# A change to a kernel

A Trainium2 kernel in Tile for eight cores. Each change is traced through the code before it is run; then its result is given, and at the end why.

## The inputs

From the reference program:

~~~python
kernel_name = 'mk_macaron_d1_jaxref_r4_e87e2b'
~~~

The reference program's inputs, by name, type and shape, before any split over the cores:

~~~text
L0_attn_x: bfloat16 [16, 512, 256]
L0_attn_Wq: bfloat16 [256, 1024]
L0_attn_bq: bfloat16 [1024]
L0_attn_Wkv: bfloat16 [256, 2048]
L0_attn_bkv: bfloat16 [2048]
L0_attn_Wo: bfloat16 [1024, 256]
L0_attn_bo: bfloat16 [256]
L0_ffn_slot_query: bfloat16 [1, 16, 256]
L0_ffn_d_Wq: bfloat16 [256, 256]
L0_ffn_d_Wk: bfloat16 [256, 256]
L0_ffn_d_Wv: bfloat16 [256, 256]
L0_ffn_d_Wo: bfloat16 [256, 256]
L0_ffn_d_bq: bfloat16 [256]
L0_ffn_d_bk: bfloat16 [256]
L0_ffn_d_bv: bfloat16 [256]
L0_ffn_d_bo: bfloat16 [256]
L0_ffn_c_Wq: bfloat16 [256, 256]
L0_ffn_c_Wk: bfloat16 [256, 256]
L0_ffn_c_Wv: bfloat16 [256, 256]
L0_ffn_c_Wo: bfloat16 [256, 256]
L0_ffn_c_bq: bfloat16 [256]
L0_ffn_c_bk: bfloat16 [256]
L0_ffn_c_bv: bfloat16 [256]
L0_ffn_c_bo: bfloat16 [256]
L0_ffn_e_ln_g: bfloat16 [16, 256]
L0_ffn_e_ln_b: bfloat16 [16, 256]
L0_ffn_e_W1: bfloat16 [16, 256, 1024]
L0_ffn_e_b1: bfloat16 [16, 1024]
L0_ffn_e_Wg: bfloat16 [16, 256, 1024]
L0_ffn_e_bg: bfloat16 [16, 1024]
L0_ffn_e_W2: bfloat16 [16, 1024, 256]
L0_ffn_e_b2: bfloat16 [16, 256]
~~~

## The kernel

This version passes the check below. Parts that the changes do not touch are left out, as marked.

~~~python
import contextlib
import numpy as np
import ml_dtypes
import concourse.bass as bass
from concourse import mybir
from concourse.replica_groups import get_cc_xor_peer_info
F32 = mybir.dt.float32
BF16 = mybir.dt.bfloat16
F16 = mybir.dt.float16
ACT = mybir.ActivationFunctionType
ALU = mybir.AluOpType
AX = mybir.AxisListType
GROUPS = [list(range(8))]
EXP_SET = "natural_log_exp_and_others"
ALL8 = ("core_a", "core_b", "hbm")
def input_shard_spec():
    spec = {"L0_attn_x": (ALL8, None, None)}
    for n, nd in (("ln_g", 2), ("ln_b", 2), ("W1", 3), ("b1", 2), ("Wg", 3), ("bg", 2), ("W2", 3), ("b2", 2)):
        spec["L0_ffn_e_" + n] = (ALL8,) + (None,) * (nd - 1)
    return spec
C_ID, C_NEG, C_BDM, C_SEL, C_FIRST = np.cumsum([0, 128, 128, 8, 16]).tolist()
C_BS, C_OBD, C_EX, C_CAUS, C_COS, C_SIN, C_END = np.cumsum([C_FIRST, 512, 128, 1024, 128, 512, 512]).tolist()
def _consts():
    p = np.arange(128)
    c = np.zeros((128, C_END), np.float32)
    c[:, C_ID:C_NEG] = np.eye(128)
    c[:, C_NEG:C_BDM] = -np.eye(128)
    c[:, C_BDM:C_SEL] = (p[:, None] // 16) == np.arange(8)[None, :]
    c[:, C_SEL:C_FIRST] = (p[:, None] % 16) == np.arange(16)[None, :]
    c[:, C_BS:C_OBD] = (p[:, None] == np.arange(512)[None, :] // 16) & (np.arange(512)[None, :] % 16 < 8)
    c[:, C_OBD:C_EX] = (p[:, None] // 16) == (p[None, :] // 16)
    c[:, C_CAUS:C_COS] = p[:, None] <= p[None, :]
    ang = (10000.0 ** (-2.0 * (p % 32) / 64.0))[:, None] * np.arange(512)[None, :]
    c[:, C_COS:C_SIN] = np.cos(ang)
    c[:, C_SIN:C_END] = np.where((p % 64) < 32, -1.0, 1.0)[:, None] * np.sin(ang)
    ex = c[:, C_EX:C_CAUS].reshape(128, 4, 2, 8, 16)
    for t in range(4):
        for i in range(2):
            for h in range(8):
                ex[t * 16 + 8 * i + h, t, i, h, :] = -1.0
    return c.astype(ml_dtypes.bfloat16)
class Bank:
    def __init__(self, tc):
        self.tc, self.first = tc, None
    def mm(self, out, lhsT, rhs, stop=False):
        nc = self.tc.nc
        i = nc.tensor.matmul(out, lhsT=lhsT, rhs=rhs, start=self.first is None, stop=stop, skip_group_check=True)
        if self.first is None:
            self.first = i
        else:
            self.tc.add_manual_dep(
                i.ins, self.first.ins.name,
                mybir.DependencyInfo(mybir.DependencyClass.NoSync, mybir.DependencyReason.DATA),
                reason="bank clear first",
            )
        return i
def kernel(tc, ins, outs):
    nc = tc.nc
    out = outs[0]
    I = {k[3:]: v.ap() if hasattr(v, "ap") and callable(v.ap) else v for k, v in ins.items()}
    consts_d = nc.inline_tensor(_consts(), name="consts")
    with tc.sbuf_pool(name="w", bufs=1) as W, tc.sbuf_pool(name="a", bufs=1) as A, \
            tc.sbuf_pool(name="tl", bufs=2) as TL, tc.sbuf_pool(name="t", bufs=1) as T, \
            tc.psum_pool(name="ps", bufs=2) as PS:
        def big():
            return PS.tile([128, 2, 512], F32, name="s", bufs=2)
        def otile():
            return PS.tile([128, 2, 512], F32, name="o", bufs=1)
        def gt(shape, dt=F32):
            return PS.tile(shape, dt, name="g", bufs=2)
        def bank():
            return Bank(tc)
        first = contextlib.ExitStack()
        HP = first.enter_context(tc.sbuf_pool(name="hp", bufs=1, reuse_waits="tile"))
        nc.scalar.preload_act_table_set(EXP_SET)
        x0 = [A.tile([128, 4, 256], BF16, name="x0_%d" % b) for b in range(2)]
        xd = I["attn_x"].rearrange("b (t p) d -> p b t d", p=128)
        cst = W.tile([128, C_END], BF16, name="cst")
        def load2(name, cols, eng, pool=W):
            t = pool.tile([128, 2, cols], BF16, name="w_" + name)
            eng.dma_start(out=t[:], in_=I[name].rearrange("(k p) n -> p k n", p=128))
            return t
        R_DQ, R_DV, R_DBO, R_N1 = 0, 2, 4, 6
        R_G, R_B, R_B2, R_CQ, R_CK, R_CV, R_BQ, R_BK, R_BV, R_N = (6 + np.cumsum([0, 4, 4, 4, 2, 2, 2, 8, 8, 8])).tolist()
        stg1 = A.tile([R_N1, 128], BF16, name="stg1")
        stg = A.tile([R_N - R_N1, 128], BF16, name="stg")
        cols = lambda nm: I[nm].rearrange("(r c) -> r c", c=128)
        ecols = lambda nm: I[nm].rearrange("e (r c) -> (e r) c", c=128)
        SY = nc.sync
        SY.dma_start(out=x0[0][:], in_=xd[:, 0])
        SY.dma_start(out=cst[:, 0:C_FIRST], in_=consts_d[:, 0:C_FIRST])
        dWk = load2("ffn_d_Wk", 256, SY, HP)
        slot = A.tile([16, 256], BF16, name="slot")
# ... lines 94 to 105 left out
        cWq = load2("ffn_c_Wq", 256, SY)
        eb = W.tile([32, 128], BF16, name="eb")
# ... lines 108 to 110 left out
        eW1 = W.tile([128, 2, 2, 1024], BF16, name="eW1")
        eWg = W.tile([128, 2, 2, 1024], BF16, name="eWg")
        eW2 = W.tile([128, 2, 8, 256], BF16, name="eW2")
        SY.dma_start(out=eW1[:], in_=I["ffn_e_W1"].rearrange("e (k p) f -> p e k f", p=128))
        SY.dma_start(out=eWg[:], in_=I["ffn_e_Wg"].rearrange("e (k p) f -> p e k f", p=128))
        cbo = A.tile([128, 256], BF16, name="cbo")
# ... lines 117 to 123 left out
        wqk = W.tile([128, 2, 2, 1024], BF16, name="wqk")
        SY.dma_start(out=wqk[:, 0], in_=I["attn_Wq"].rearrange("(k p) n -> p k n", p=128))
        SY.dma_start(out=wqk[:, 1], in_=wkv[:, :, 0:1024])
        aWv = W.tile([128, 2, 1024], BF16, name="aWv")
        SY.dma_start(out=aWv[:], in_=wkv[:, :, 1024:2048])
        aWo = W.tile([128, 8, 256], BF16, name="aWo")
        SY.dma_start(out=aWo[:], in_=I["attn_Wo"].rearrange("(k p) n -> p k n", p=128))
        abo = A.tile([1, 256], BF16, name="abo")
# ... lines 132 to 142 left out
        ident16 = W.tile([128, 128], F16, name="ident16")
        ident32 = W.tile([128, 128], F32, name="ident32")
        sel32 = W.tile([128, 16], F32, name="sel32")
# ... lines 146 to 148 left out
        epst = W.tile([128, 1], F32, name="epst")
        nc.vector.memset(epst[:], 1e-5)
        onet = W.tile([128, 1], F32, name="onet")
        nc.vector.memset(onet[:], 1.0)
        mean32 = W.tile([128, 128], F32, name="mean32")
        nc.vector.memset(mean32[:], 1.0 / 256.0)
        def split(pool, name, src, hp, eng=None, **kw):
            hi = pool.tile(list(src.shape), F16, name=name + "h", **kw)
            (eng or nc.vector.tensor_copy)(out=hi[:], in_=src)
            if not hp:
                return [hi]
            lo = pool.tile(list(src.shape), F16, name=name + "l", **kw)
            nc.vector.tensor_tensor(out=lo[:], in0=src, in1=hi[:], op=ALU.subtract)
            return [hi, lo]
        def terms(a, b):
            return [(x, y) for i, x in enumerate(a) for j, y in enumerate(b) if i + j < 2]
        def rstd_of(var_ap, n, name):
            ln = TL.tile([128, n], F32, name="ln" + name)
            p = var_ap.shape[0]
            nc.scalar.activation(out=ln[0:p], in_=var_ap, func=ACT.Ln, bias=epst[0:p, :])
            rs = TL.tile([128, n], F32, name="rs" + name)
            nc.scalar.activation(out=rs[0:p], in_=ln[0:p], func=ACT.Exp, scale=-0.5)
            return rs
        def layernorm_T(x, xnT, hp, pool=TL, ps=gt):
            dt = F32 if hp else xnT[0].dtype
            xn = pool.tile([128, 4, 256], dt, name="xn%d" % hp, bufs=1)
            def scale():
                st = TL.tile([128, 4, 6], F32, name="st")
                mv = TL.tile([128, 4, 2], F32, name="mv")
                for t in range(4):
                    nc.vector.bn_stats(out=st[:, t, :], in_=x[:, t, :])
                for t in range(4):
                    nc.vector.bn_aggr(out=mv[:, t, :], in_=st[:, t, :])
                rs = rstd_of(mv[:, :, 1], 4, "a")
                nb = TL.tile([128, 4], F32, name="nb")
                nc.vector.scalar_tensor_tensor(out=nb[:], in0=mv[:, :, 0], scalar=-1.0, in1=rs[:], op0=ALU.mult, op1=ALU.mult)
                for t in range(4):
                    if t % 2 == 0:
                        nc.scalar.activation(out=xn[:, t, :], in_=x[:, t, :], func=ACT.Identity,
                                             bias=nb[:, t:t + 1], scale=rs[:, t:t + 1])
                    else:
                        nc.vector.tensor_scalar(out=xn[:, t, :], in0=x[:, t, :], scalar1=rs[:, t:t + 1],
                                                scalar2=nb[:, t:t + 1], op0=ALU.mult, op1=ALU.add)
            def turn():
                idt = {F32: ident32, F16: ident16}.get(dt)
                idt = ident if idt is None else idt[:]
                if hp:
                    for k in range(2):
                        tp = ps([128, 512], F32)
                        for t in range(4):
                            nc.tensor.transpose(tp[:, t * 128:(t + 1) * 128], xn[:, t, k * 128:(k + 1) * 128], idt)
                        nc.scalar.copy(out=xnT[0][:, k, :], in_=tp[:])
                        nc.vector.tensor_tensor(out=xnT[1][:, k, :], in0=tp[:], in1=xnT[0][:, k, :], op=ALU.subtract)
                else:
                    for k, copy in enumerate((nc.vector.tensor_copy, nc.scalar.copy)):
                        tp = ps([128, 512], dt)
                        for t in range(4):
                            nc.tensor.transpose(tp[:, t * 128:(t + 1) * 128], xn[:, t, k * 128:(k + 1) * 128], idt)
                        copy(out=xnT[0][:, k, :], in_=tp[:])
            return [scale, turn]
        def exchange(dst, src):
            with tc.collective(replica_groups=GROUPS, shared_outs=[dst[:]], sems=1) as cc:
                (recv,) = cc.sems
                inc = cc.remote_dma_broadcast_einops(dst[:], src[:], remote_sem=recv, rearrange="R p S f -> S p R f")
                cc.wait_inc(recv, inc, acquire=[dst[:]])
        B2 = range(2)
        def first_attention(x, b, xnT, hp, pool, VdL, S, ps=gt):
            np_ = 2 if hp else 1
            dAp = dA[:np_]
            mx = T.tile([128, 2], F16, name="mx", bufs=2)
            PT = [(T, pool)[n].tile([128, 4, 256], F16, name="PT%d" % n, bufs=2) for n in range(np_)]
            U = T.tile([128, 2, 128], F32, name="U", bufs=2)
            attn = S["attn"] = T.tile([128, 2, 16], F32 if hp else F16, name="attn%d" % hp, bufs=2)
            def peak():
                for i in range(2):
                    sp = ps([128, 512])
                    for k in range(2):
                        nc.tensor.matmul(sp[:], lhsT=dA[0][:, k, i * 128:(i + 1) * 128], rhs=xnT[0][:, k, :],
                                         start=k == 0, stop=k == 1)
                    nc.vector.tensor_reduce(out=mx[:, i:i + 1], in_=sp[:], axis=AX.X, op=ALU.max)
# ... lines 229 to 243 left out
            def weigh():
                sb_ = big()
                for t2 in range(2):
# ... lines 247 to 257 left out
                    if hp:
                        P32 = pool.tile([128, 2, 256], F32, name="P32", bufs=2)
# ... lines 260 to 264 left out
            def mix():
                op = ps([128, 2, 129])
                rr = T.tile([128, 2], F32, name="rr", bufs=2)
# ... lines 268 to 281 left out
            def gather_heads():
                ap_ = ps([128, 2, 16])
                for i in range(2):
                    nc.tensor.matmul(ap_[:, i, :], lhsT=U[:, i, :], rhs=sel32[:], start=True, stop=True)
                for i in range(2):
                    nc.vector.tensor_scalar(out=attn[:, i, :], in0=ap_[:, i, :], scalar1=bias[:, R_DV + i:R_DV + i + 1],
                                            scalar2=None, op0=ALU.add)
            return layernorm_T(x, xnT, hp, pool, ps) + [peak, values, weigh, mix, gather_heads]
        def send_slots(S, hp, ps=gt):
            np_ = 2 if hp else 1
            attnT = split(T, "attnT", S["attn"][:], True) if hp else [S["attn"]]
            ops = ps([128, 2, 16])
            bk = bank()
            for k in range(2):
                for i in range(2):
                    for n in range(np_):
                        bk.mm(ops[:, k, :], dWo[:, i, k * 128:(k + 1) * 128], attnT[n][:, i, :], stop=i == 1 and n == np_ - 1)
            o_s = T.tile([128, 8, 4], F32, name="o_s", bufs=2)
            nc.vector.tensor_tensor(out=o_s[:].rearrange("p r (k e) -> p k r e", k=2),
                                    in0=ops[:].rearrange("p k (r e) -> p k r e", e=2),
                                    in1=dcT[:].rearrange("p r k e -> p k r e"), op=ALU.add)
            S["o_r"] = A.tile([128, 8, 4], F32, name="o_r", bufs=2)
            exchange(S["o_r"], o_s)
        def experts(S, hp, ps=gt):
# ... lines 306 to 308 left out
            def slot_norm():
                o_r = S["o_r"]
                orv = o_r[:].rearrange("p r (k e) -> p r k e", k=2)
                sq = T.tile([128, 8, 4], F32, name="sq")
# ... lines 313 to 319 left out
                m2 = T.tile([128, 16], F32, name="m2")
                var = T.tile([128, 16], F32, name="var")
                lnv = T.tile([128, 16], F32, name="lnv")
                rs = T.tile([128, 16], F32, name="rsx")
                cg = T.tile([128, 8, 4], F32, name="cg")
# ... lines 325 to 334 left out
                hT = tl["hT"] = T.tile([128, np_, 8, 2, 2], F16, name="hT%d" % hp)
                hp_ = [hT[:, n].rearrange("p r k e -> p (r k e)") for n in range(np_)]
                if hp:
                    h32 = T.tile([128, 8, 4], F32, name="h32")
# ... lines 339 to 344 left out
                obT = tl["obT"] = T.tile([128, 8, 4], F32, name="obT")
                nc.gpsimd.tensor_tensor(out=obT[:].rearrange("p r y -> p (r y)"), in0=o_r[:].rearrange("p r y -> p (r y)"),
                                        in1=flat(rep_["b2"]), op=ALU.add)
            def up():
                hT = tl["hT"]
                zp = tl["z"] = ps([128, 512 if hp else 256])
                zp = zp[:].rearrange("p (w e f n c) -> p w e f n c", w=2, e=2, f=8, n=np_)
                bk = bank()
                bk.mm(zp.rearrange("p w e f n c -> p (w e f) (n c)"), eb[:], bsel.rearrange("p (m c) -> p m c", c=16)[:, :, 0:8 * np_])
                for w, Wt in enumerate((eW1, eWg)):
                    for e in range(2):
                        for f in range(8):
                            for k in range(2):
                                bk.mm(zp[:, w, e, f], Wt[:, e, k, f * 128:(f + 1) * 128], hT[:, :, :, k, e], stop=k == 1)
            def silu():
                zp = tl["z"]
                if hp:
                    z = T.tile([128, 256], F32, name="z")
# ... lines 363 to 369 left out
                u = T.tile([128, 2, 128], F32, name="u")
                uf = u[:].rearrange("p w c -> p (w c)")
                nc.scalar.activation(out=uf, in_=zf, func=ACT.Exp, scale=-1.0)
                nc.scalar.activation(out=uf, in_=uf, func=ACT.Ln, bias=onet[:])
                nc.scalar.activation(out=uf, in_=uf, func=ACT.Exp, scale=-1.0)
                nc.vector.tensor_tensor(out=uf, in0=zf, in1=uf, op=ALU.mult)
                ug = tl["ug"] = T.tile([128, np_, 2, 8, 8], F16, name="ug%d" % hp)
                gf = [ug[:, n].rearrange("p e f c -> p (e f c)") for n in range(np_)]
                if hp:
                    ug32 = T.tile([128, 128], F32, name="ug32")
# ... lines 380 to 384 left out
            def down():
                ug = tl["ug"]
                yp = gt([128, 2, 2, np_, 8])
                bk = bank()
                for e in range(2):
                    for f in range(8):
                        for k in range(2):
                            bk.mm(yp[:, k, e], eW2[:, e, f, k * 128:(k + 1) * 128], ug[:, :, e, f, :], stop=f == 7)
                y_s = T.tile([128, 8, 4], F32, name="y_s", bufs=2)
                yo = y_s[:].rearrange("p r m -> p m r")
                yv = yp[:].rearrange("p k e n r -> p (k e) n r")
                for n in range(np_):
                    nc.vector.tensor_tensor(out=yo, in0=yv[:, :, n], in1=yo if n else tl["obT"][:].rearrange("p r m -> p m r"), op=ALU.add)
                S["y_r"] = A.tile([128, 8, 4], F32, name="y_r", bufs=2)
                exchange(S["y_r"], y_s)
            return [slot_norm, up, silu, down]
        def project_q(xnT, hp, S, ps=gt):
            np_ = 2 if hp else 1
            qT = S["qT"] = [A.tile([128, 2, 512], F16, name="qT%d" % n, bufs=2) for n in range(np_)]
            def run():
                for i in range(2):
                    qp = ps([128, 512])
                    for k in range(2):
                        for n in range(np_):
                            nc.tensor.matmul(qp[:], lhsT=cWq[:, k, i * 128:(i + 1) * 128], rhs=xnT[n][:, k, :],
                                             start=k == 0 and n == 0, stop=k == 1 and n == np_ - 1)
                    bq = bias[:, R_CQ + i:R_CQ + i + 1]
                    nc.scalar.activation(out=qT[0][:, i, :], in_=qp[:], func=ACT.Identity, bias=bq)
                    if hp:
                        nc.vector.scalar_tensor_tensor(out=qT[1][:, i, :], in0=qp[:], scalar=bq, in1=qT[0][:, i, :],
                                                       op0=ALU.add, op1=ALU.subtract)
            return run
        def second_attention(S, b, x, x_out, hp):
            np_ = 2 if hp else 1
            tl = {}
            def keys_values():
                yv = S["y_r"][:].rearrange("p r (k e) -> p k r e", k=2)
                oT = [T.tile([128, 2, 16], F16, name="oT%d" % n) for n in range(np_)]
                ov_ = [t[:].rearrange("p k (r e) -> p k r e", e=2) for t in oT]
                nc.vector.tensor_copy(out=ov_[0], in_=yv)
                if hp:
                    nc.vector.tensor_tensor(out=ov_[1], in0=yv, in1=ov_[0], op=ALU.subtract)
                kvp = gt([128, 2, 2, 16])
                bk = bank()
                for w, Wt in enumerate((cWk, cWv)):
                    for i in range(2):
                        for k in range(2):
                            for n in range(np_):
                                bk.mm(kvp[:, w, i, :], Wt[:, k, i * 128:(i + 1) * 128], oT[n][:, k, :], stop=k == 1 and n == np_ - 1)
                k32 = T.tile([128, 2, 16], F32 if hp else F16, name="k32_%d" % hp)
                v16 = T.tile([128, 2, 16], F16, name="v16")
                for w, r0, sc, dst in ((0, R_CK, 0.25, k32), (1, R_CV, 1.0, v16)):
                    for i in range(2):
                        nc.vector.tensor_scalar(out=dst[:, i, :], in0=kvp[:, w, i, :],
                                                scalar1=bias[:, r0 + i:r0 + i + 1], scalar2=sc, op0=ALU.add, op1=ALU.mult)
                kk = split(T, "kk", k32[:], True) if hp else [k32]
                def blocks(eng, nm, src):
                    t = T.tile([128, 2, 128], F16, name=nm)
                    eng.tensor_tensor(out=t[:].rearrange("p i (h s) -> p i h s", h=8),
                                      in0=src[:].unsqueeze(2).broadcast_to([128, 2, 8, 16]),
                                      in1=bdm.unsqueeze(1).unsqueeze(3).broadcast_to([128, 2, 8, 16]), op=ALU.mult)
                    return t
                tl["k"] = [blocks(nc.vector, "BDk%d" % n, kk[n]) for n in range(np_)]
                tl["v"] = blocks(nc.gpsimd, "BDv", v16)
            def row_max():
                s1 = big()
                s1v = s1[:].rearrange("p a (t c) -> p (a t) c", t=2)
                for t in range(4):
                    for i in range(2):
                        nc.tensor.matmul(s1v[:, t, i * 128:(i + 1) * 128],
                                         lhsT=S["qT"][0][:, i, t * 128:(t + 1) * 128], rhs=tl["k"][0][:, i, :],
                                         start=True, stop=True)
                    if t % 2 == 1:
                        a = t // 2
                        nc.vector.tensor_reduce(out=mx2[:, b, 32 * a:32 * a + 32],
                                                in_=s1[:, a].rearrange("p (n s) -> p n s", s=16), axis=AX.X, op=ALU.max)
            def max_T():
                mp = gt([128, 128], F16)
                nc.tensor.transpose(mp[:], mx2[:, b, :], ident16[:])
                mT = tl["mT"] = T.tile([128, 128], F16, name="mT")
                nc.vector.tensor_copy(out=mT[:], in_=mp[:])
                vop = gt([128, 2, 256])
                for i in range(2):
                    nc.tensor.matmul(vop[:, i, :], lhsT=tl["v"][:, i, :], rhs=cWo[:, i, :], start=True, stop=True)
                VO = tl["VO"] = T.tile([128, 2, 256], F16, name="VO")
                nc.vector.scalar_tensor_tensor(out=VO[:], in0=vop[:], scalar=0.5, in1=cbo[:].unsqueeze(1).broadcast_to([128, 2, 256]),
                                               op0=ALU.mult, op1=ALU.add)
            def probs():
                P = tl["P"] = T.tile([128, 2, 512], F16, name="PTc")
                s2 = big()
                for i in range(2):
                    bk = bank()
                    for bd_, q_ in terms(tl["k"], S["qT"]):
                        bk.mm(s2[:, i, :], bd_[:, i, :], q_[:, i, :])
                    for t in range(4):
                        bk.mm(s2[:, i, t * 128:(t + 1) * 128], expd[:, t, i, :], tl["mT"][:], stop=t == 3)
                    nc.scalar.activation(out=P[:, i, :], in_=s2[:, i, :], func=ACT.Exp)
            def normalise():
                P = tl["P"]
                lp = big()
                for i in range(2):
                    nc.tensor.matmul(lp[:, i, :], lhsT=onesBD, rhs=P[:, i, :], start=True, stop=True)
                    lnl = T.tile([128, 512], F32, name="lnl")
                    nc.scalar.activation(out=lnl[:], in_=lp[:, i, :], func=ACT.Ln)
                    rl = T.tile([128, 512], F16, name="rl", bufs=2)
                    nc.scalar.activation(out=rl[:], in_=lnl[:], func=ACT.Exp, scale=-1.0)
                    nc.vector.tensor_tensor(out=P[:, i], in0=P[:, i], in1=rl[:], op=ALU.mult)
            def finish():
                xp = big()
                for t2 in range(2):
                    bk = bank()
                    for i in range(2):
                        for tt in range(2):
                            t = 2 * t2 + tt
                            bk.mm(xp[:, t2, tt * 256:(tt + 1) * 256], tl["P"][:, i, t * 128:(t + 1) * 128], tl["VO"][:, i, :],
                                  stop=i == 1)
                    sl = slice(2 * t2, 2 * t2 + 2)
                    nc.vector.tensor_tensor(out=x_out[:, sl, :], in0=xp[:, t2, :].rearrange("p (t d) -> p t d", t=2),
                                            in1=x[:, sl, :], op=ALU.add)
            return [keys_values, row_max, max_T, probs, normalise, finish]
        def alt(shape, dt=F32):
            t = big()
            n = int(np.prod(shape[1:]))
            v = t[:].rearrange("p a c -> p (a c)")
            if dt != F32:
                v = v.bitcast(dt)
            v = v[:, 0:n]
            return v if len(shape) == 2 else v.rearrange("p (a c) -> p a c", a=shape[1])
        x1 = [A.tile([128, 4, 256], F32, name="x1_%d" % b) for b in B2]
        S1 = [{}, {}]
# ... lines 515 to 517 left out
        slotT = HP.tile([128, 2, 16], BF16, name="slotT")
# ... lines 519 to 523 left out
        dWkT = HP.tile([128, 2, 256], BF16, name="dWkT")
        nc.vector.tensor_copy(out=dWkT[:], in_=wps[:])
        bias = W.tile([128, R_N], F32, name="bias")
# ... lines 527 to 529 left out
        qps = gt([128, 2, 16])
# ... lines 531 to 534 left out
        qT16 = HP.tile([128, 2, 16], F32, name="qT16")
# ... lines 536 to 538 left out
        BDq = HP.tile([128, 2, 128], F32, name="BDq")
# ... lines 540 to 547 left out
        for k in range(2):
            for i in range(2):
                for n, part in enumerate(BDq2):
                    bk.mm(aps[:, k, i * 128:(i + 1) * 128], dWkT[:, i, k * 128:(k + 1) * 128], part[:, i, :], stop=n == 1)
        dA = split(W, "dA", aps[:], True)
        Vd = [W.tile([128, 4, 2, 129], F16, name="Vd%d" % b) for b in B2]
        VdL = [HP.tile([128, 4, 2, 128], F16, name="VdL%d" % b) for b in B2]
        for b in B2:
            nc.gpsimd.memset(Vd[b][:, :, :, 128:129].rearrange("p t i o -> p (t i o)"), 1.0)
        dcT = W.tile([128, 8, 2, 2], F32, name="dcT")
        for k in range(2):
            nc.gpsimd.tensor_scalar(
                out=dcT[:, :, k], in0=slotT[:, k, :].rearrange("p (r e) -> p r e", e=2),
                scalar1=bias[:, R_DBO + k:R_DBO + k + 1], scalar2=None, op0=ALU.add)
        bps = gt([128, R_N - R_N1], BF16)
        nc.tensor.transpose(bps[:], stg[:], ident[0:R_N - R_N1, 0:R_N - R_N1])
        nc.vector.tensor_copy(out=bias[:, R_N1:R_N], in_=bps[:])
        rep_ = {}
        for nm, r0 in (("g", R_G), ("b", R_B), ("b2", R_B2)):
            rep_[nm] = W.tile([128, 8, 2, 2], F32, name="rep" + nm)
            for k in range(2):
                nc.gpsimd.tensor_copy(out=rep_[nm][:, :, k],
                                      in_=bias[:, r0 + k:r0 + 4:2].unsqueeze(1).broadcast_to([128, 8, 2]))
        mx2 = W.tile([128, 2, 128], F16, name="mx2")
        nc.gpsimd.memset(mx2[:], 0.0)
        nc.gpsimd.tensor_scalar(out=cbo[:], in0=cbo[:], scalar1=1.0 / 32.0, scalar2=None, op0=ALU.mult)
        xnT = [[A.tile([128, 2, 512], F16, name="xnT%d" % n, bufs=2) for n in range(2)] for b in B2]
        d0 = first_attention(x0[0], 0, xnT[0], True, HP, VdL[0], S1[0])
        d1 = first_attention(x0[1], 1, xnT[1], True, HP, VdL[1], S1[1], alt)
        e0, e1 = (experts(S1[b], True, ps) for b, ps in enumerate((gt, alt)))
        c0, c1 = (second_attention(S1[b], b, x0[b], x1[b], True) for b in B2)
        q0 = project_q(xnT[0], True, S1[0])
        q1 = project_q(xnT[1], True, S1[1], alt)
        s0 = lambda: send_slots(S1[0], True)
        s1 = lambda: send_slots(S1[1], True, alt)
        def warm(k, src):
            wp = otile()
            for _ in range(k):
                nc.tensor.matmul(wp[:, 0, :], lhsT=ident, rhs=src, start=True, stop=True)
        def run(fs, src):
            for f in fs:
                if isinstance(f, int):
                    warm(f, src)
                else:
                    f()
        THREE = {mybir.EngineType.PE, mybir.EngineType.DVE, mybir.EngineType.Activation}
        d0[0]()
        d0[1]()
        with tc.manual_schedule(engines=THREE):
            run((d0[2], d1[0], d0[3], d0[4], d1[1], d0[5], d0[6], q0, s0, d1[2], d1[3], e0[0], d1[4], e0[1], e0[2], d1[5],
                 e0[3], d1[6], s1, 2), eW1[:, 0, 0, 0:512])
        xn1T = [A.tile([128, 2, 512], BF16, name="xn1T%d" % b) for b in B2]
        n0, n1 = (layernorm_T(x1[b], [xn1T[b]], False) for b in B2)
        with tc.manual_schedule(engines=THREE):
            run((c0[0], 3, c0[1], 2, c0[2], c0[3], e1[0], c0[4], e1[1], c0[5], n0[0], 4, n0[1]),
                eW1[:, 0, 0, 0:512])
        first.close()
        x2 = [A.tile([128, 4, 256], F32, name="x2_%d" % b) for b in B2]
        Rall = [A.tile([128, 8, 2, 4], F32, name="Rall%d" % b) for b in B2]
        xn2T = [[A.tile([128, 2, 512], F16, name="xnT0", bufs=2)] for b in B2]
        x3 = [A.tile([128, 4, 256], BF16, name="x0_%d" % b) for b in B2]
        S2 = [{}, {}]
        OFF = [0, 512, 896, 1152, 1280]
        def qk_project(b, c, w, qk):
            pp = gt([128, 512])
            for k in range(2):
                nc.tensor.matmul(pp[:], lhsT=wqk[:, w, k, bass.ds(128 * c, 128)], rhs=xn1T[b][:, k, :], start=k == 0, stop=k == 1)
            nc.scalar.activation(out=qk[:, w, :], in_=pp[:], func=ACT.Identity, bias=bias[:, bass.ds((R_BQ, R_BK)[w] + c, 1)])
        def swap_halves(qs, qk):
            for h in range(4):
                g = h ^ 1
                nc.sync.dma_start(out=qs[32 * h:32 * h + 32], in_=qk[32 * g:32 * g + 32])
        def rotate(qr, qk, qs):
            nc.vector.tensor_tensor(out=qk[:], in0=qk[:], in1=cosT.unsqueeze(1).broadcast_to([128, 2, 512]), op=ALU.mult)
            nc.vector.tensor_tensor(out=qs[:], in0=qs[:], in1=sinT.unsqueeze(1).broadcast_to([128, 2, 512]), op=ALU.mult)
            nc.vector.tensor_tensor(out=qr[:], in0=qk[:], in1=qs[:], op=ALU.add)
        def v_project(Va, b, t, hf):
            vp = gt([128, 512])
            for k in range(2):
                nc.tensor.matmul(vp[:], lhsT=xn1T[b][:, k, t * 128:(t + 1) * 128],
                                 rhs=aWv[:, k, 512 * hf:512 * hf + 512], start=k == 0, stop=k == 1)
            nc.vector.tensor_copy(out=Va[:, t, 8 * hf:8 * hf + 8, 0:64], in_=vp[:].rearrange("p (h d) -> p h d", h=8))
        def to_OT(dst, c, Os):
            tp = gt([128, 512], BF16)
            for i in range(4):
                nc.tensor.transpose(tp[:, i * 128:(i + 1) * 128], Os[:, i].rearrange("p h d -> p (h d)"), ident)
            nc.vector.tensor_scalar(out=dst, in0=tp[:], scalar1=bias[:, bass.ds(R_BV + c, 1)], scalar2=None, op0=ALU.add)
        def out_begin(OT, cs):
            xp = big()
            bks = [bank(), bank()]
            for t in range(4):
                bks[t // 2].mm(xp[:, t // 2, (t % 2) * 256:(t % 2) * 256 + 256], causal[0:1, :], abo[:])
            out_more(OT, cs, xp, bks)
            return xp, bks
        def out_more(OT, cs, xp, bks):
            for t in range(4):
                for c in cs:
                    bks[t // 2].mm(xp[:, t // 2, (t % 2) * 256:(t % 2) * 256 + 256], OT[:, c, t * 128:(t + 1) * 128], aWo[:, c, :],
                                   stop=c == 7)
        def out_end(b, xp):
            for t2 in range(2):
                sl = slice(2 * t2, 2 * t2 + 2)
                nc.vector.tensor_tensor(out=x2[b][:, sl, :], in0=xp[:, t2, :].rearrange("p (t d) -> p t d", t=2),
                                        in1=x1[b][:, sl, :], op=ALU.add)
        def count_safe(b):
            R_ = Rall[b][:].rearrange("p c h i -> p (c h i)")
            hi_ok = TL.tile([128, 64], F32, name="hi_ok", bufs=1)
            nc.vector.tensor_scalar(out=hi_ok[:], in0=R_, scalar1=1e25, scalar2=None, op0=ALU.is_le)
            ok = TL.tile([128, 64], F32, name="ok", bufs=1)
            nc.vector.scalar_tensor_tensor(out=ok[:], in0=R_, scalar=1e-25, in1=hi_ok[:], op0=ALU.is_ge, op1=ALU.mult)
            okc = TL.tile([128, 2], F32, name="okc", bufs=1)
# ... lines 659 to 662 left out
            oki = TL.tile([1, 1], mybir.dt.int32, name="oki", bufs=2)
            nc.vector.tensor_copy(out=oki[:], in_=okp[0:1, :])
            return oki
        def with_max(b, oki, OT):
            n_ok = nc.values_load(oki[0:1, 0:1], min_val=0, max_val=128)
            with tc.If(n_ok < 128, preferred_fallthrough_block=False):
                with tc.sbuf_pool(name="tb%d" % b, bufs=1) as TB:
                    Vb = TB.tile([128, 4, 128], BF16, name="Vb")
                    qk = TB.tile([128, 2, 512], BF16, name="qkb")
                    qs = TB.tile([128, 2, 512], BF16, name="qsb")
                    qr = TB.tile([128, 2, 512], BF16, name="qrb")
                    Os = TB.tile([128, 4, 2, 64], BF16, name="Osb")
                    with tc.For_i(0, 8, 1) as c:
                        vp = gt([128, 512])
                        for t in range(4):
                            for k in range(2):
                                nc.tensor.matmul(vp[:, t * 128:(t + 1) * 128], lhsT=xn1T[b][:, k, t * 128:(t + 1) * 128],
                                                 rhs=aWv[:, k, bass.ds(128 * c, 128)], start=k == 0, stop=k == 1)
                        nc.vector.tensor_copy(out=Vb[:].rearrange("p t d -> p (t d)"), in_=vp[:])
                        for w in range(2):
                            qk_project(b, c, w, qk)
                        swap_halves(qs, qk)
                        rotate(qr, qk, qs)
                        for i in range(4):
                            for hh in range(2):
                                hs = slice(64 * hh, 64 * hh + 64)
                                sp = gt([128, 512])
                                nc.tensor.matmul(sp[:], lhsT=qr[hs, 0, i * 128:(i + 1) * 128], rhs=qr[hs, 1, :], start=True, stop=True)
                                sm = TB.tile([128, 512], F32, name="sm")
                                nc.vector.tensor_copy(out=sm[:], in_=sp[:])
                                nc.gpsimd.affine_select(out=sm[:], in_=sm[:], pattern=[[-1, 512]], compare_op=ALU.is_ge,
                                                        fill=-3.0e38, base=128 * i, channel_multiplier=1)
                                nm = TB.tile([128, 1], F32, name="nm")
                                nc.vector.tensor_reduce(out=nm[:], in_=sm[:], axis=AX.X, op=ALU.max)
                                nc.vector.tensor_scalar(out=sm[:], in0=sm[:], scalar1=nm[:], scalar2=None, op0=ALU.subtract)
                                ls = TB.tile([128, 1], F32, name="ls")
                                nc.scalar.activation(out=sm[:], in_=sm[:], func=ACT.Exp, scale=0.125, accum_out=ls[:])
                                lr = TB.tile([128, 1], F32, name="lr")
                                nc.vector.reciprocal(out=lr[:], in_=ls[:])
                                pn = TB.tile([128, 512], BF16, name="pn")
                                nc.vector.tensor_scalar(out=pn[:], in0=sm[:], scalar1=lr[:], scalar2=None, op0=ALU.mult)
                                tp = gt([128, 512], BF16)
                                for j in range(i + 1):
                                    nc.tensor.transpose(tp[:, j * 128:(j + 1) * 128], pn[:, j * 128:(j + 1) * 128], ident)
                                pt = TB.tile([128, 512], BF16, name="pt")
                                nc.vector.tensor_copy(out=pt[:, 0:128 * (i + 1)], in_=tp[:, 0:128 * (i + 1)])
                                op = gt([128, 64])
                                for j in range(i + 1):
                                    nc.tensor.matmul(op[:], lhsT=pt[:, j * 128:(j + 1) * 128], rhs=Vb[:, j, 64 * hh:64 * hh + 64],
                                                     start=j == 0, stop=j == i)
                                nc.vector.tensor_copy(out=Os[:, i, hh, :], in_=op[:])
                        to_OT(OT[:, bass.ds(c, 1), :].rearrange("p o t -> p (o t)"), c, Os)
                    xp, _ = out_begin(OT, range(8))
                    out_end(b, xp)
        od = out.rearrange("(r b) (t p) d -> b r p t d", b=2, p=128)
        pieces = ((0, 2), (2, 4))
        def gather(b, every):
            with tc.collective(replica_groups=GROUPS, shared_outs=[every[:]], sems=len(pieces), stream="gather",
                               alternate_barrier_sems=True) as cc:
                for (t0, t1), sem in zip(pieces, cc.sems):
                    dst = every[:, :, t0 * 256:t1 * 256]
                    for arm in tc.SwitchCoreId([mybir.EngineType.Pool], n=128):
                        me = arm.logical % 8
                        if me == 0:
                            if t0 == 0:
                                cc.wait_entry_barrier(synchronizes=[every[:]])
                            total = sum(bin(get_cc_xor_peer_info(arm.logical + r, r).peer_dma_mask).count("1") for r in range(1, 8))
                            cc.wait_inc(sem, total, acquire=[dst])
                        else:
                            to = get_cc_xor_peer_info(arm.logical, me)
                            cc.remote_dma(dst[:, me, :], x3[b][:, t0:t1, :].rearrange("p t d -> p (t d)"), remote_sem=sem,
                                          pid=to.peer_pid, routing_id=to.peer_routing_id, dma_engine_mask=to.peer_dma_mask)
        def store(b, every):
            ev = every[:].rearrange("p r (t d) -> p r t d", d=256)
            for t0, t1 in pieces:
                nc.sync.dma_start(out=od[b, 0, :, t0:t1], in_=x3[b][:, t0:t1, :])
                for t in range(t0, t1):
                    nc.sync.dma_start(out=od[b, 1:8, :, t].rearrange("r p d -> p r d"), in_=ev[:, 1:8, t])
        def clear(every):
            for r in range(8):
                nc.gpsimd.memset(every[:, r, :], 0.0)
        with tc.sbuf_pool(name="ta", bufs=2, reuse_waits="tile") as TA:
            Va = [TA.tile([128, 4, 16, 65], BF16, name="Va%d" % b, bufs=1) for b in B2]
            OTs = {}
            U_ = [(b, c) for b in range(2) for c in range(8)]
            st = {}
            def proj(u, w):
                if u < 16:
                    if w == 0:
                        st["qk", u] = TA.tile([128, 2, 512], BF16, name="qk", bufs=4)
                    qk_project(*U_[u], w, st["qk", u])
                    if w == 1:
                        st["qs", u] = TA.tile([128, 2, 512], BF16, name="qs", bufs=3)
                        swap_halves(st["qs", u], st["qk", u])
            def rot(u):
                if u < 16:
                    st["qr", u] = TA.tile([128, 2, 512], BF16, name="qr", bufs=3)
                    rotate(st["qr", u], st.pop(("qk", u)), st.pop(("qs", u)))
            def scores(u, js):
                if u >= 16:
                    return
                if js[0] == 0:
                    st["P", u] = TA.tile([128, 2, 1280], BF16, name="P")
# ... lines 766 to 775 left out
            def mask(u, j):
                if u < 16:
                    step = OFF[j + 1] - OFF[j]
                    if OFF[j] + 2 * step <= 1280:
                        v = st["P", u][:, :, OFF[j]:OFF[j] + 2 * step].rearrange("p h (a c) -> p h a c", a=2)[:, :, :, 0:128]
                        nc.gpsimd.tensor_tensor(out=v, in0=v, in1=causal.unsqueeze(1).unsqueeze(1).broadcast_to([128, 2, 2, 128]),
                                                op=ALU.mult)
                    else:
                        for jj in (j, j + 1):
                            v = st["P", u][:, :, OFF[jj]:OFF[jj] + 128]
                            nc.gpsimd.tensor_tensor(out=v, in0=v, in1=causal.unsqueeze(1).broadcast_to([128, 2, 128]), op=ALU.mult)
            def pv(u, i0, i1):
# ... lines 788 to 799 left out
                if i1 == 4:
                    ov = op[:, :, 0:260].rearrange("p h (i c) -> p h i c", c=65)
                    nc.vector.reciprocal(out=Rall[b][:, c], in_=ov[:, :, :, 64])
                    Os = st["Os", u] = TA.tile([128, 4, 2, 64], BF16, name="Os")
                    nc.vector.tensor_tensor(out=Os[:].rearrange("p i h d -> p h i d"), in0=ov[:, :, :, 0:64],
                                            in1=Rall[b][:, c].unsqueeze(3).broadcast_to([128, 2, 4, 64]), op=ALU.mult)
            def tr(u):
                if 0 <= u < 16:
                    b, c = U_[u]
                    if c == 0:
                        OTs[b] = TA.tile([128, 8, 512], BF16, name="OT", bufs=1)
# ... lines 811 to 819 left out
            vs = [(b, t, hf) for b in B2 for hf in range(2) for t in range(4)]
            def vstep(k=1):
                for _ in range(k):
                    if vs:
                        v_project(Va[vs[0][0]], *vs.pop(0))
            aside = []
            def side(k=1):
                for _ in range(k):
                    if aside:
                        f = aside.pop(0)
                        if f:
                            f()
            def step(n):
                scores(n, (0,))
                proj(n + 3, 0)
                rot(n + 2)
                side()
                scores(n, (1,))
                mask(n, 0)
                pv(n - 1, 0, 2)
                proj(n + 3, 1)
                side()
                scores(n, (2, 3))
                mask(n, 2)
                pv(n - 1, 2, 4)
                tr(n - 2)
                if n == 9:
                    st["oki"] = count_safe(0)
                side()
                vstep(2 if n < 2 else 0 if n < 5 else 1 if n < 7 else 2)
            for b in B2:
                nc.vector.memset(Va[b][:, :, :, 64:65].rearrange("p t i o -> p (t i o)"), 1.0)
            with tc.manual_schedule(engines=THREE):
                proj(0, 0)
                proj(0, 1)
                proj(1, 0)
                proj(1, 1)
                proj(2, 0)
                proj(2, 1)
                e1[2]()
                vstep(2)
                e1[3]()
                vstep(1)
                rot(0)
                vstep(1)
                rot(1)
            aside += [q1, c1[0], None, c1[1], None, c1[2], c1[3], None, c1[4], None, c1[5], n1[0], None, None, n1[1]]
            with tc.manual_schedule(engines={mybir.EngineType.PE}):
                for n in range(10):
                    step(n)
            assert not aside
            with_max(0, st["oki"], OTs[0])
            d = first_attention(x2[0], 0, xn2T[0], False, TL, None, S2[0])
            e = experts(S2[0], False)
            c0 = second_attention(S2[0], 0, x2[0], x3[0], False)
            aside += [d[0], None, d[1], project_q(xn2T[0], False, S2[0]), d[2], d[3], d[4], None, d[5], None, d[6],
                      lambda: send_slots(S2[0], False), None, None, e[0], None, e[1], e[2], None, e[3], None, None, c0[0]]
            with tc.manual_schedule(engines={mybir.EngineType.PE}):
                for n in range(10, 18):
                    step(n)
                assert not aside
            oki = count_safe(1)
            with_max(1, oki, OTs[1])
        with tc.sbuf_pool(name="ev", bufs=1, reuse_waits="tile") as EV:
            every = [EV.tile([128, 8, 1024], BF16, name="every%d" % b) for b in B2]
            for ev in every:
                clear(ev)
            d = first_attention(x2[1], 1, xn2T[1], False, TL, None, S2[1], alt)
            with tc.manual_schedule(engines={mybir.EngineType.PE}):
                d[0]()
                c0[1]()
                c0[2]()
                d[1]()
                c0[3]()
                d[2]()
                c0[4]()
                d[3]()
                d[4]()
                c0[5]()
                gather(0, every[0])
                d[5]()
                d[6]()
                send_slots(S2[1], False)
                store(0, every[0])
                project_q(xn2T[1], False, S2[1])()
                for f in experts(S2[1], False) + second_attention(S2[1], 1, x2[1], x3[1], False):
                    f()
            gather(1, every[1])
            store(1, every[1])
~~~

## The check

Each version is built for the chip and then run in the instruction-level simulator with its race detector on. The run must end, and the outputs must be finite and agree with the reference within bounds. A version can fail by a data race, a semaphore race, a deadlock, NaN or inf, wrong values, a read of memory that it has not written, or a refusal by the build. The simulator fills memory that was never written with NaN and refuses most reads of bytes that still belong to an earlier tile. Tile gives a tile its slot at its first write; tiles of one tag take their slots in the order in which the code first writes them, while other ready work may be reordered; a deadlock over slots is found when the kernel is built.

## Change 1, to the kernel above

~~~diff
--- before.py
+++ after.py
@@ -58,6 +58,7 @@
     nc = tc.nc
     out = outs[0]
     I = {k[3:]: v.ap() if hasattr(v, "ap") and callable(v.ap) else v for k, v in ins.items()}
+    zeros_d = nc.inline_tensor(np.zeros((128, 1024), ml_dtypes.bfloat16), name="zeros")
     consts_d = nc.inline_tensor(_consts(), name="consts")
     with tc.sbuf_pool(name="w", bufs=1) as W, tc.sbuf_pool(name="a", bufs=1) as A, \
             tc.sbuf_pool(name="tl", bufs=2) as TL, tc.sbuf_pool(name="t", bufs=1) as T, \
@@ -398,22 +399,27 @@
                 S["y_r"] = A.tile([128, 8, 4], F32, name="y_r", bufs=2)
                 exchange(S["y_r"], y_s)
             return [slot_norm, up, silu, down]
-        def project_q(xnT, hp, S, ps=gt):
+        def project_q(xnT, hp, S):
             np_ = 2 if hp else 1
             qT = S["qT"] = [A.tile([128, 2, 512], F16, name="qT%d" % n, bufs=2) for n in range(np_)]
-            def run():
-                for i in range(2):
-                    qp = ps([128, 512])
+            qps = []
+            def mm():
+                qp2 = otile()
+                for i in range(2):
+                    qp = qp2[:, i, :]
+                    qps.append(qp)
                     for k in range(2):
                         for n in range(np_):
-                            nc.tensor.matmul(qp[:], lhsT=cWq[:, k, i * 128:(i + 1) * 128], rhs=xnT[n][:, k, :],
+                            nc.tensor.matmul(qp, lhsT=cWq[:, k, i * 128:(i + 1) * 128], rhs=xnT[n][:, k, :],
                                              start=k == 0 and n == 0, stop=k == 1 and n == np_ - 1)
+            def add():
+                for i, qp in enumerate(qps):
                     bq = bias[:, R_CQ + i:R_CQ + i + 1]
-                    nc.scalar.activation(out=qT[0][:, i, :], in_=qp[:], func=ACT.Identity, bias=bq)
+                    nc.scalar.activation(out=qT[0][:, i, :], in_=qp, func=ACT.Identity, bias=bq)
                     if hp:
-                        nc.vector.scalar_tensor_tensor(out=qT[1][:, i, :], in0=qp[:], scalar=bq, in1=qT[0][:, i, :],
+                        nc.vector.scalar_tensor_tensor(out=qT[1][:, i, :], in0=qp, scalar=bq, in1=qT[0][:, i, :],
                                                        op0=ALU.add, op1=ALU.subtract)
-            return run
+            return mm, add
         def second_attention(S, b, x, x_out, hp):
             np_ = 2 if hp else 1
             tl = {}
@@ -577,7 +583,7 @@
         e0, e1 = (experts(S1[b], True, ps) for b, ps in enumerate((gt, alt)))
         c0, c1 = (second_attention(S1[b], b, x0[b], x1[b], True) for b in B2)
         q0 = project_q(xnT[0], True, S1[0])
-        q1 = project_q(xnT[1], True, S1[1], alt)
+        q1 = project_q(xnT[1], True, S1[1])
         s0 = lambda: send_slots(S1[0], True)
         s1 = lambda: send_slots(S1[1], True, alt)
         def warm(k, src):
@@ -594,12 +600,12 @@
         d0[0]()
         d0[1]()
         with tc.manual_schedule(engines=THREE):
-            run((d0[2], d1[0], d0[3], d0[4], d1[1], d0[5], d0[6], q0, s0, d1[2], d1[3], e0[0], d1[4], e0[1], e0[2], d1[5],
+            run((d0[2], d1[0], d0[3], d0[4], d1[1], d0[5], d0[6], *q0, s0, d1[2], d1[3], e0[0], d1[4], e0[1], e0[2], d1[5],
                  e0[3], d1[6], s1, 2), eW1[:, 0, 0, 0:512])
         xn1T = [A.tile([128, 2, 512], BF16, name="xn1T%d" % b) for b in B2]
         n0, n1 = (layernorm_T(x1[b], [xn1T[b]], False) for b in B2)
         with tc.manual_schedule(engines=THREE):
-            run((c0[0], 3, c0[1], 2, c0[2], c0[3], e1[0], c0[4], e1[1], c0[5], n0[0], 4, n0[1]),
+            run((c0[0], 3, c0[1], 2, c0[2], c0[3], e1[0], c0[4], e1[1], c0[5], n0[0], q1[0], n0[1]),
                 eW1[:, 0, 0, 0:512])
         first.close()
         x2 = [A.tile([128, 4, 256], F32, name="x2_%d" % b) for b in B2]
@@ -738,9 +744,6 @@
                 nc.sync.dma_start(out=od[b, 0, :, t0:t1], in_=x3[b][:, t0:t1, :])
                 for t in range(t0, t1):
                     nc.sync.dma_start(out=od[b, 1:8, :, t].rearrange("r p d -> p r d"), in_=ev[:, 1:8, t])
-        def clear(every):
-            for r in range(8):
-                nc.gpsimd.memset(every[:, r, :], 0.0)
         with tc.sbuf_pool(name="ta", bufs=2, reuse_waits="tile") as TA:
             Va = [TA.tile([128, 4, 16, 65], BF16, name="Va%d" % b, bufs=1) for b in B2]
             OTs = {}
@@ -852,28 +855,26 @@
             with tc.manual_schedule(engines=THREE):
                 proj(0, 0)
                 proj(0, 1)
+                e1[2]()
+                q1[1]()
                 proj(1, 0)
                 proj(1, 1)
                 proj(2, 0)
                 proj(2, 1)
-                e1[2]()
                 vstep(2)
                 e1[3]()
-                vstep(1)
                 rot(0)
-                vstep(1)
+                vstep(2)
                 rot(1)
-            aside += [q1, c1[0], None, c1[1], None, c1[2], c1[3], None, c1[4], None, c1[5], n1[0], None, None, n1[1]]
+            aside += [c1[0], None, None, c1[1], None, c1[2], c1[3], None, c1[4], None, c1[5], n1[0], None, None, n1[1]]
             with tc.manual_schedule(engines={mybir.EngineType.PE}):
                 for n in range(10):
                     step(n)
             assert not aside
             with_max(0, st["oki"], OTs[0])
             d = first_attention(x2[0], 0, xn2T[0], False, TL, None, S2[0])
-            e = experts(S2[0], False)
-            c0 = second_attention(S2[0], 0, x2[0], x3[0], False)
-            aside += [d[0], None, d[1], project_q(xn2T[0], False, S2[0]), d[2], d[3], d[4], None, d[5], None, d[6],
-                      lambda: send_slots(S2[0], False), None, None, e[0], None, e[1], e[2], None, e[3], None, None, c0[0]]
+            aside += [d[0], None, None, None, d[1], None, d[2], None, d[3], d[4], None, None, d[5], None, None, d[6], None,
+                      lambda: send_slots(S2[0], False)]
             with tc.manual_schedule(engines={mybir.EngineType.PE}):
                 for n in range(10, 18):
                     step(n)
@@ -883,26 +884,15 @@
         with tc.sbuf_pool(name="ev", bufs=1, reuse_waits="tile") as EV:
             every = [EV.tile([128, 8, 1024], BF16, name="every%d" % b) for b in B2]
             for ev in every:
-                clear(ev)
+                nc.sync.dma_start(out=ev[:], in_=zeros_d[:, :].unsqueeze(1).broadcast_to([128, 8, 1024]))
             d = first_attention(x2[1], 1, xn2T[1], False, TL, None, S2[1], alt)
+            e0, e1 = (experts(S2[b], False) for b in B2)
+            q0, q1 = (project_q(xn2T[b], False, S2[b]) for b in B2)
+            c0, c1 = (second_attention(S2[b], b, x2[b], x3[b], False) for b in B2)
             with tc.manual_schedule(engines={mybir.EngineType.PE}):
-                d[0]()
-                c0[1]()
-                c0[2]()
-                d[1]()
-                c0[3]()
-                d[2]()
-                c0[4]()
-                d[3]()
-                d[4]()
-                c0[5]()
-                gather(0, every[0])
-                d[5]()
-                d[6]()
-                send_slots(S2[1], False)
-                store(0, every[0])
-                project_q(xn2T[1], False, S2[1])()
-                for f in experts(S2[1], False) + second_attention(S2[1], 1, x2[1], x3[1], False):
+                for f in (d[0], e0[0], d[1], e0[1], d[2], e0[2], d[3], e0[3], d[4], *q0, d[5], c0[0], d[6],
+                          lambda: send_slots(S2[1], False), c0[1], *q1, c0[2], c0[3], e1[0], c0[4], e1[1], e1[2], c0[5],
+                          lambda: gather(0, every[0]), lambda: store(0, every[0]), e1[3], *c1):
                     f()
             gather(1, every[1])
             store(1, every[1])
~~~

### Trace

1. Hunks in order.
 - `zeros_d`: new inline DRAM constant [128, 1024] bf16, 2048 bytes per row.
 - `project_q`: loses `ps`; returns `mm, add`; its PSUM moves to one `otile()` (tag "o", bufs=1, two banks).
 - `q1` loses `alt`; `*q0` is spliced into the first run; `q1[0]` replaces the warm count 4 in the second run.
 - `clear` is removed.
 - In the third THREE block `e1[2]` moves up, `q1[1]` is added and the `vstep` calls are merged.
 - First `aside`: q1 out. Second `aside`: ends at `send_slots(S2[0])`.
 - EV block: `every` is filled by `nc.sync.dma_start` from `zeros_d`; experts, q and second attention of batch 0 are interleaved there with batch 1.

2. PSUM total. "s" is 2 slots of 2 banks, "o" is 1 slot of 2 banks, "g" is 2 slots of 1 bank: 4 + 2 + 2 = 8. No tag was added to the pool and no tag's slots or size changed, so the sum holds. `qp2[:, i, :]` is 512 fp32, 2048 bytes, exactly bank i, so each matmul stays in one bank.

3. Accumulation in `mm`. For i=0, hp: (k,n) = (0,0) starts, (0,1), (1,0), (1,1) stops, all in bank 0. i=1 does the same in bank 1. The Trainium skill states that a first matmul clears the written bits of its own 2 KiB bank only, so the start for i=1 leaves bank 0's bits and data alone. For hp False the flags are k==0 and k==1. Sound.

4. `add`: who reads what? The loop runs over `qps`, filled when `mm` is called; both calls of each pair occur, `mm` first. ScalarE reads bank i and writes `qT[0][:, i]`; VectorE reads bank i and takes `qT[0][:, i]` as in1, so it follows by that dependence. One PSUM tensor input on the VectorE instruction, which is legal. Could ScalarE on bank 1 collide with VectorE on bank 0? Different banks; no collision by the bank rule. The local name `qps` hides the outer `qps` tile only inside `project_q`.

5. Could the single "o" slot deadlock? First run: q0 mm, q0 add, ..., then `2` warms; the warm tile waits for q0 add, earlier on ScalarE and VectorE. Second run: warm 3, warm 2, then q1[0] takes the slot after the last warm. It stays held across `n0[1]`, proj(0,0), proj(0,1), e1[2], until q1[1]. Printed users of "o" in that interval: `n0[1]` uses gt; `qk_project` uses gt; silu's printed lines open no PSUM tile; silu's z was opened in e1[1] through alt. None asks for "o". `pv` opens its tile in left-out lines, but its first effective call is pv(0,...) in step 1, behind q1[1]. No cycle.

6. Does q1[0] read its operands in time? It reads xnT[1] in pool A, written by d1[1] in the first run, and cWq in W. Neither is in HP, so `first.close()` does not touch them. qT's second slot is written in q1[1], before c1[1] reads it in row_max. Closed by `c1[0], None, None, c1[1]` coming after that block.

7. Third block by engine. PE: six proj passes, four v_project calls and the down matmuls. ScalarE: two biases of proj(0), then silu with its three printed activations, then two from q1[1], then the four biases of proj(1) and proj(2). z holds one "s" slot from e1[1]; c0[5] uses the other slot and frees it through its adds. The proj gt tiles rotate in two slots, each freed by its bias activation. vstep total: 2+2 = 4, formerly 2+1+1 = 4. `e1[3]` still precedes the use of `S["y_r"]` in c1[0].

8. First aside: 15 entries, 30 side calls in steps 0 to 9. n1[1] is entry 15, the third side of step 4. The first batch 1 projection is proj(8,0) in step 5. In steps 0 and 1 vstep takes 4 more, reaching 8, all of batch 0; step 5 takes the first batch 1 piece, after n1[1]. The assert holds.

9. Second aside: 18 entries; steps 10 to 17 give 24 sides. It empties. The last entry sets `S2[0]["o_r"]`, read by e0[0] in the EV block: set before use.

10. Tag reuse across the two batches in EV. xnT0 has two slots: xn2T[0] and xn2T[1] live together now, since q0 reads the former after d[1] wrote the latter. The earlier holders xnT[0] and xnT[1] had their last reads in q0 and q1[0]. Two slots suffice. qT0: S2[0] and S2[1] take the slots of S1[0] and S1[1], last read in the probs calls of phase one. BDk0, BDv, mT, VO, PTc are single: c0[5] precedes `*c1`. hT0, obT, ug0 are single: e0[3] precedes e1[0]. `tl` in second_attention is per call; in experts its creation is left out. o_r and y_r have two slots for two live batches.

11. PE order in EV against "s" and "g". up(e0) holds one g from e0[1] to e0[2]; d[2] between uses alt, an "s" tile per i. d[5]'s `op` is alt and c0[0] uses gt. send_slots(S2[1]) uses gt. c0[1], c0[3], c0[4], c0[5] each open one "s". up(e1) holds one g from e1[1] until silu in e1[2] has read it; c0[5] uses "s". Each tile's readers need no later PE work, as far as the printed lines show; mix, values and weigh are partly left out.

12. q0 and q1 in EV both use "o": q0's add comes right after its mm, and q1's mm waits for that. With steps 10 to 17 done, pv has no further claim.

13. The zero fill. Source AP is [1024,128],[0,8],[1,1024] in DRAM; destination [128,8,1024] bf16. The Trainium skill allows a repeated source (a broadcast), while each destination element is named once. Dtypes match, so the sync queue needs no cast. 128 outer rows give 16 engines, 64 data runs each, far below 65,535. All bytes of `every` are written, as eight memsets did.

14. Is the fill ordered against the bytes beneath it and the remote writes? EV has `reuse_waits="tile"`, so each fill waits for TA tiles on those bytes, the swap DMAs included. Remote writes: `shared_outs=[every[:]]` and `cc.wait_entry_barrier(synchronizes=[every[:]])` remain, so readiness must follow the fill, now a DMA semaphore wait; Tile generates it from the declared access. On cores with me != 0 the store reads zeros, from this same fill. Nothing in the diff drops a wait.

15. Could reordered collectives lock the cores? Default-stream order is o_r0, y_r0, o_r1, y_r1, unchanged. gather(0) now lies between o_r1 and y_r1. Its sends need x3[0] from c0[5], which precedes it in the code, and no part of it needs y_r1. All cores run the same order. The stores on sync wait for gather(0) with only later stores behind them.

16. Values: the arithmetic of q, experts and attention is unchanged, merely moved; x3[0] is complete in c0[5] before gather reads it, by Tile's dependence.

17. Weighing: no fault emerged. The riskiest new access is the sync-queue fill of `every` ahead of remote writes, closed by `shared_outs=[every[:]]` with the entry barrier; next is the "o" slot held across blocks, closed by `q1[1]()` preceding every later user. The forecast is a pass, with left-out lines as the residual doubt.

Verdict before the run: it passes the check (chance of passing: 81 in 100).

### Result

The version passed the check.

## Why change 1 passed

A near version deadlocked:

~~~text
concourse.bass_interp.DeadlockException: Deadlock detected!
Tile s_988 (needed by I-989, InstMatmult from kernel.py::412) is waiting for a slot of tag 's' (without tag= or offset=, a tile's tag is its name) of pool 'ps' (bufs=2); all of that tag's slots are held by s_886, s_983.
If the tiles on a line above must be live at the same time, raise bufs= for their tag or give some of them another tag.
Core 0, ins I-990, InstMatmult from kernel.py::412 deadlocked waiting for instruction I-989, InstMatmult from kernel.py::412 to start in instruction I-990
[cut]
~~~

From that version to this one:

~~~diff
--- before.py
+++ after.py
@@ -400,22 +400,23 @@
                 exchange(S["y_r"], y_s)
             return [slot_norm, up, silu, down]
-        def project_q(xnT, hp, S, ps=gt):
+        def project_q(xnT, hp, S):
             np_ = 2 if hp else 1
             qT = S["qT"] = [A.tile([128, 2, 512], F16, name="qT%d" % n, bufs=2) for n in range(np_)]
             qps = []
             def mm():
-                for i in range(2):
-                    qp = ps([128, 512])
+                qp2 = otile()
+                for i in range(2):
+                    qp = qp2[:, i, :]
                     qps.append(qp)
                     for k in range(2):
                         for n in range(np_):
-                            nc.tensor.matmul(qp[:], lhsT=cWq[:, k, i * 128:(i + 1) * 128], rhs=xnT[n][:, k, :],
+                            nc.tensor.matmul(qp, lhsT=cWq[:, k, i * 128:(i + 1) * 128], rhs=xnT[n][:, k, :],
                                              start=k == 0 and n == 0, stop=k == 1 and n == np_ - 1)
             def add():
                 for i, qp in enumerate(qps):
                     bq = bias[:, R_CQ + i:R_CQ + i + 1]
-                    nc.scalar.activation(out=qT[0][:, i, :], in_=qp[:], func=ACT.Identity, bias=bq)
+                    nc.scalar.activation(out=qT[0][:, i, :], in_=qp, func=ACT.Identity, bias=bq)
                     if hp:
-                        nc.vector.scalar_tensor_tensor(out=qT[1][:, i, :], in0=qp[:], scalar=bq, in1=qT[0][:, i, :],
+                        nc.vector.scalar_tensor_tensor(out=qT[1][:, i, :], in0=qp, scalar=bq, in1=qT[0][:, i, :],
                                                        op0=ALU.add, op1=ALU.subtract)
             return mm, add
@@ -583,5 +584,5 @@
         c0, c1 = (second_attention(S1[b], b, x0[b], x1[b], True) for b in B2)
         q0 = project_q(xnT[0], True, S1[0])
-        q1 = project_q(xnT[1], True, S1[1], alt)
+        q1 = project_q(xnT[1], True, S1[1])
         s0 = lambda: send_slots(S1[0], True)
         s1 = lambda: send_slots(S1[1], True, alt)
~~~

The place most likely to break is q1's PSUM hold: `q1[0]` runs before `n0[1]`, and its reader `q1[1]` comes in the next block after `proj(0, 1)` and `e1[2]()`. Over that stretch `e1[1]` already holds z in an "s" slot through `alt`, until silu reads it in `e1[2]`.

In the near version q1's `mm` opened one `alt` tile per i, so two more "s" tiles. The message shows the second, s_988 for I-989, waiting on `s_886, s_983`; s_983 is q1's i=0 tile, since its four matmuls fill the numbers up to s_988; s_886 must be z, the only other "s" tile that the printed code still has open there, though the message names neither source. I-990 waits behind I-989 on the tensor queue. Likely, with `THREE` keeping code order, silu sits behind proj(0)'s bias activations, whose matmuls sit behind I-989, and q1's `add` is later still. Neither slot can be freed.

`qp2 = otile()` takes one two-bank tile of tag "o" for both i. Its holders on either side, the warms and (in left-out lines, so inferred) `pv`, are earlier or later than `q1[0]` to `q1[1]`; no printed call between asks for "o". The deciding rule comes from the code and message: a tag's live tiles must not exceed its bufs, which is 2 for tag "s". That deadlock is found while building, so nothing reached a chip.

The trace in hindsight. Step 5 decided it: it follows the "o" slot from the last warm through `q1[0]` to `q1[1]()`. Step 7 gives the other half, that z holds one "s" slot. Neither joins them into what two more `alt` tiles would have done. The recounts agree: 15 entries against 30 sides, 18 against 24, four vstep pieces, 64 runs per engine.

The pass settles the doubts over slots, the zero fill and the order of the exchanges in the simulator. Step 5's account of `pv` and silu, step 12's remark on `pv`, and steps 10 and 11 on experts, mix, values and weigh rested on left-out lines.

To carry over. When a PSUM producer is split from its reader and other calls run between, count the tiles of that tag still open across the gap, including those opened earlier, and check that each slot's freeing reader does not sit behind the waiting matmul in the fixed engine order.
